# A change to a kernel

A Trainium2 kernel in Tile. Each change is traced through the code before it is run; then its result is given, and at the end why.

## The inputs

From the reference program:

~~~python
kernel_name = 'mk_conv_preact_d2_conv_nchw192_5630f3'
~~~

The reference program's inputs, by name, type and shape:

~~~text
x: float32 [4, 192, 128, 128]
L0_conv_conv1_w: float32 [48, 192]
L0_conv_mag_s_w: float32 [16, 16, 3, 3]
L0_conv_mag_s_b: float32 [16]
L0_conv_mag_f_w: float32 [16, 16]
L0_conv_mag_f_b: float32 [16]
L0_conv_mag_w: float32 [16, 16]
L0_conv_mag_b: float32 [16]
L0_conv_pha_w: float32 [16, 16]
L0_conv_pha_b: float32 [16]
L0_conv_conv_0_w: float32 [16, 16]
L0_conv_conv_0_b: float32 [16]
L0_conv_conv_1_w: float32 [16, 16]
L0_conv_conv_1_b: float32 [16]
L0_conv_conv2_w: float32 [192, 48]
L1_conv_ln_g: float32 [192]
L1_conv_ln_b: float32 [192]
L1_conv_in_proj_w: float32 [768, 192]
L1_conv_conv_w: float32 [384, 1, 4]
L1_conv_conv_b: float32 [384]
L1_conv_x_proj_w: float32 [44, 384]
L1_conv_dt_proj_w: float32 [384, 12]
L1_conv_dt_proj_b: float32 [384]
L1_conv_A_log: float32 [384, 16]
L1_conv_Dp: float32 [384]
L1_conv_out_proj_w: float32 [192, 384]
~~~

## The kernel

This version passes the check below.

~~~python
import math
from contextlib import ExitStack
import numpy as np
import concourse.bass as bass
import concourse.tile as tile
from concourse import mybir
from concourse.masks import make_identity
F32 = mybir.dt.float32
I32 = mybir.dt.int32
AF = mybir.ActivationFunctionType
ALU = mybir.AluOpType
PSUM = bass.MemoryType.PSUM
DRAM = bass.MemoryType.DRAM
S = 128
C = 192
CH = 96
GROUP = 6
NC = 16
L = S // 2 + 1
LO, HI = 19, 109
WIN = HI - LO
DI = 384
NJ = DI // 128
NS = 16
RANK = 12
T = 512
ROWS = 8
PIECE = ROWS * S
NPIECE = S // ROWS
TWO_PI_HI = 6.28125
TWO_PI_MID = 0.0019350051879882812
TWO_PI_LO = 2.0 * math.pi - TWO_PI_HI - TWO_PI_MID
ROUND = 12582912.0
PI_F32 = 3.1415925
def _bc(ap, axis, n):
    a = ap.unsqueeze(axis)
    shape = list(a.shape)
    shape[axis] = n
    return a.to_broadcast(shape)
def _group_stats(nc, small, psum, g_ones, mv, out, eps):
    ps = psum.tile([CH, 512], F32, name="ps")
    nc.tensor.matmul(ps[:, 0:2], g_ones, mv[:, :, 0], start=True, stop=True)
    nc.vector.tensor_scalar(out[:, :, 0], ps[:, 0:2], 1.0 / GROUP, None, ALU.mult)
    d = small.tile([CH, 2], F32, name="gs_d")
    nc.vector.tensor_sub(d, mv[:, :, 0], out[:, :, 0])
    nc.vector.tensor_mul(d, d, d)
    nc.vector.tensor_add(d, d, mv[:, :, 1])
    ps2 = psum.tile([CH, 512], F32, name="ps")
    nc.tensor.matmul(ps2[:, 0:2], g_ones, d, start=True, stop=True)
    v = small.tile([CH, 2], F32, name="gs_v")
    nc.vector.tensor_scalar(v, ps2[:, 0:2], 1.0 / GROUP, eps, ALU.mult, ALU.add)
    nc.scalar.activation(v, v, AF.Sqrt)
    nc.vector.reciprocal(out[:, :, 1], v)
def _polar(nc, pool, re, im, n):
    def tmp():
        return pool.tile([128, NC * L], F32, name="u")[:, 0:n]
    mag, b = tmp(), tmp()
    nc.scalar.activation(mag, re, AF.Square)
    nc.scalar.activation(b, im, AF.Square)
    nc.gpsimd.tensor_add(mag, mag, b)
    nc.scalar.activation(mag, mag, AF.Sqrt)
    ax, ay, big, pha = b, tmp(), tmp(), tmp()
    nc.scalar.activation(ax, re, AF.Abs)
    nc.scalar.activation(ay, im, AF.Abs)
    nc.vector.tensor_tensor(big, ax, ay, ALU.max)
    nc.vector.tensor_scalar(big, big, 1e-37, None, ALU.max)
    nc.vector.tensor_tensor(pha, ax, ay, ALU.min)
    nc.vector.reciprocal(big, big)
    nc.vector.tensor_mul(pha, pha, big)
    nc.vector.tensor_tensor(ax, ay, ax, ALU.is_gt)
    nc.scalar.activation(pha, pha, AF.Arctan)
    nc.vector.tensor_scalar(ay, pha, -1.0, math.pi / 2, ALU.mult, ALU.add)
    nc.vector.copy_predicated(pha, ax.bitcast(I32), ay)
    nc.vector.tensor_scalar(ax, re, 0.0, None, ALU.is_lt)
    nc.vector.tensor_scalar(ay, pha, -1.0, math.pi, ALU.mult, ALU.add)
    nc.vector.copy_predicated(pha, ax.bitcast(I32), ay)
    nc.vector.scalar_tensor_tensor(
        pha.bitcast(I32), im.bitcast(I32), -2147483648, pha.bitcast(I32),
        ALU.bitwise_and, ALU.bitwise_or,
    )
    return mag, pha
def _from_polar(nc, pool, half_pi, mag, pha, n):
    def tmp():
        return pool.tile([128, NC * L], F32, name="u")[:, 0:n]
    k, co = tmp(), tmp()
    nc.vector.tensor_scalar(k, pha, 1.0 / (2.0 * math.pi), ROUND, ALU.mult, ALU.add)
    nc.vector.tensor_scalar(k, k, -ROUND, None, ALU.add)
    for part in (TWO_PI_HI, TWO_PI_MID, TWO_PI_LO):
        nc.vector.scalar_tensor_tensor(pha, k, -part, pha, ALU.mult, ALU.add)
    nc.vector.tensor_scalar(pha, pha, PI_F32, -PI_F32, ALU.min, ALU.max)
    nc.scalar.activation(co, pha, AF.Abs)
    nc.scalar.activation(co, co, AF.Sin, bias=half_pi, scale=-1.0)
    nc.scalar.activation(pha, pha, AF.Sin)
    nc.vector.tensor_mul(pha, pha, mag)
    nc.vector.tensor_mul(mag, co, mag)
    return mag, pha
def layer0(tc, x, xmid, st2, w):
    nc = tc.nc
    B = x.shape[0]
    with ExitStack() as ctx:
        def pool(name, bufs, **kw):
            return ctx.enter_context(tc.tile_pool(name=name, bufs=bufs, **kw))
        cp = pool("l0c", 1)
        dram = pool("l0d", 2, space=DRAM)
        xp = pool("l0x", 5)
        xnp = pool("l0n", 2)
        sp = pool("l0s", 2)
        imp = pool("l0i", 2)
        zp = pool("l0z", 2)
        up = pool("l0u", 10)
        qp = pool("l0q", 1)
        psA = pool("l0p", 4, space=PSUM)
        psB = pool("l0r", 2, space=PSUM)
        def const(name):
            src = w[name]
            t = cp.tile(list(src.shape), F32, name="c_" + name)
            nc.sync.dma_start(out=t, in_=src)
            return t
        g_ones, w1T, w2T, c0T, c0b = (const(k) for k in ("g_ones", "w1T", "w2T", "c0T", "c0b"))
        bd, bdb, rm = const("bd"), const("bdb"), const("rowmask")
        fr_cat, fr_lhs, fi_cat = const("fr_cat"), const("fr_lhs"), const("fi_cat")
        rf_cat, rf_lhs, ri_cat, ri_out = (const(k) for k in ("rf_cat", "rf_lhs", "ri_cat", "ri_out"))
        half_pi = cp.tile([128, 1], F32, name="half_pi")
        nc.vector.memset(half_pi, math.pi / 2)
        magC = cp.tile([128, 18, WIN + 2], F32, name="magC")
        nc.vector.memset(magC, 0.0)
        dmag = []
        zrow = cp.tile([1, S], F32, name="zrow")
        nc.vector.memset(zrow, 0.0)
        for i in range(min(2, B)):
            d = dram.tile([NC * S + 2, S], F32, name=f"dmag{i}", bufs=1)
            nc.sync.dma_start(out=d[0:1, :], in_=zrow)
            nc.sync.dma_start(out=d[NC * S + 1 : NC * S + 2, :], in_=zrow)
            dmag.append(d)
        def split(v):
            return v.rearrange("(t p) f -> p t f", p=CH)
        def load(b, p):
            xt = xp.tile([CH, 2, PIECE], F32, name="xt")
            src = x[b].rearrange("c h w -> c (h w)")[:, p * PIECE : (p + 1) * PIECE]
            nc.sync.dma_start(out=xt, in_=split(src))
            return xt
        def bn(st, p, xt):
            for t in range(2):
                for q in range(PIECE // 512):
                    nc.vector.bn_stats(
                        st[:, t, p * (PIECE // 512) + q, :], xt[:, t, q * 512 : (q + 1) * 512]
                    )
        def bn_done(st, out):
            mv = sp.tile([CH, 2, 2], F32, name="mv")
            for t in range(2):
                nc.vector.bn_aggr(mv[:, t, :], st[:, t, :, :])
            _group_stats(nc, sp, psA, g_ones, mv, out, 1e-5)
        def normalized(xt, gst):
            xn = xnp.tile([CH, 2, PIECE], F32, name="xn")
            for t in range(2):
                nc.vector.tensor_scalar(
                    xn[:, t, :], xt[:, t, :], gst[:, t, 0:1], gst[:, t, 1:2],
                    ALU.subtract, ALU.mult,
                )
            return xn
        def analyse(xT, c0, cat, lhs, nl, g):
            z = zp.tile([128, 2, 4, S], F32, name="z")[:, :, :, 0:nl]
            for q in range(2):
                ps = psA.tile([128, 512], F32, name="ps")
                v = ps[:, 0 : 4 * nl].rearrange("p (c r l) -> p c r l", c=2, r=2)
                for cc in range(2):
                    nc.tensor.matmul(
                        v[:, cc].rearrange("p r l -> p (r l)"), xT[:, c0 + 4 * g + 2 * q + cc, :],
                        cat, start=True, stop=True,
                    )
                nc.scalar.copy(z[:, :, 2 * q : 2 * q + 2, :], v.rearrange("p c r l -> p r c l"))
            out = []
            for first, second in ((0, 2), (1, 0)):
                ps = psA.tile([128, 512], F32, name="ps")
                v = ps[:, 0 : 4 * nl].rearrange("p (c l) -> p c l", c=4)
                nc.tensor.matmul(v, lhs[:, first, :], z[:, 0], start=True, stop=False)
                nc.tensor.matmul(v, lhs[:, second, :], z[:, 1], start=False, stop=True)
                out.append(ps[:, 0 : 4 * nl])
            return out
        def spectrum(xT, c0, cat, lhs, nl, groups):
            n = 4 * nl * len(groups)
            re = up.tile([128, NC * L], F32, name="u")[:, 0:n]
            im = up.tile([128, NC * L], F32, name="u")[:, 0:n]
            for i, g in enumerate(groups):
                pr, pi = analyse(xT, c0, cat, lhs, nl, g)
                at = slice(4 * nl * i, 4 * nl * (i + 1))
                nc.scalar.copy(re[:, at], pr)
                nc.vector.tensor_scalar(im[:, at], pi, 0.0, None, ALU.add)
                yield
            return _polar(nc, up, re, im, n)
        def by_row(d, c0, nch):
            return d[c0 * S : (c0 + nch) * S, :].rearrange("(c k) l -> k c l", k=S)
        def linear(i, rhs, n):
            ps = psA.tile([128, 512], F32, name="ps")
            nc.tensor.matmul(ps[:, 0:n], bd[:, i, :], rhs, start=True, stop=True)
            return ps[:, 0:n]
        def analysis(b, got):
            st = sp.tile([CH, 2, NPIECE * (PIECE // 512), 6], F32, name="st")
            for p in range(NPIECE):
                bn(st, p, load(b, p))
                yield
            gst = sp.tile([CH, 2, 2], F32, name="gst")
            bn_done(st, gst)
            xT = imp.tile([128, 2 * NC, S], F32, name="img")
            for p in range(NPIECE):
                xn = normalized(load(b, p), gst)
                ps = psA.tile([128, 512], F32, name="ps")
                v = ps[:, 0 : ROWS * 2 * NC].rearrange("p (r c) -> p r c", r=ROWS)
                for r in range(ROWS):
                    for t in range(2):
                        nc.tensor.matmul(
                            v[:, r, :], xn[:, t, r * S : (r + 1) * S], w1T[:, t, NC:],
                            start=t == 0, stop=t == 1,
                        )
                nc.any.tensor_copy(
                    xT[:, :, p * ROWS : (p + 1) * ROWS], v.rearrange("p r c -> p c r")
                )
                yield
            got.update(gst=gst, xT=xT)
        def branches(b, got):
            xT = got["xT"]
            dm = dmag[b % len(dmag)]
            dp = dram.tile([NC * S, S], F32, name="dp")
            for half in range(2):
                mag, pha = yield from spectrum(
                    xT, 0, fr_cat, fr_lhs, S, (2 * half, 2 * half + 1)
                )
                for src, dst in ((mag, dm[1 : NC * S + 1, :]), (pha, dp)):
                    nc.sync.dma_start(
                        out=by_row(dst, 8 * half, 8), in_=src.rearrange("k (c l) -> k c l", c=8)
                    )
            dh = [dram.tile([NC * S, L], F32, name=f"dh{i}") for i in range(2)]
            polar = yield from spectrum(xT, NC, rf_cat, rf_lhs, L, range(4))
            for src, dst in zip(polar, dh):
                nc.sync.dma_start(
                    out=by_row(dst, 0, NC), in_=src.rearrange("k (c l) -> k c l", c=NC)
                )
            magQ = qp.tile([128, 18, S], F32, name="magQ")
            nc.sync.dma_start(
                out=magQ[:, 1:17, :], in_=dm[1 : NC * S + 1, :].rearrange("(p r) l -> p r l", r=16)
            )
            nc.sync.dma_start(
                out=magQ[:, 0:1, :], in_=dm[0 : NC * S, :].rearrange("(p r) l -> p r l", r=16)[:, 0:1, :]
            )
            nc.sync.dma_start(
                out=magQ[:, 17:18, :],
                in_=dm[2 : NC * S + 2, :].rearrange("(p r) l -> p r l", r=16)[:, 15:16, :],
            )
            nc.vector.tensor_tensor(
                magC[:, :, 1 : WIN + 1], magQ[:, :, LO:HI], _bc(rm[:, 0, :], 2, WIN), ALU.mult
            )
            nc.vector.tensor_tensor(
                magQ[:, 1:17, LO:HI], magQ[:, 1:17, LO:HI], _bc(rm[:, 1, 1:17], 2, WIN), ALU.mult
            )
            df = [dram.tile([NC * S, S], F32, name=f"df{i}") for i in range(2)]
            dpv = dp.rearrange("(p r) l -> p (r l)", r=16)
            for half in range(2):
                n = 8 * S
                mo = up.tile([128, NC * L], F32, name="u")[:, 0:n]
                po = up.tile([128, NC * L], F32, name="u")[:, 0:n]
                ph = up.tile([128, NC * L], F32, name="u")[:, 0:n]
                nc.sync.dma_start(out=ph, in_=dpv[:, half * n : (half + 1) * n])
                for q in range(2):
                    r0 = 8 * half + 4 * q
                    at = slice(512 * q, 512 * (q + 1))
                    psf = linear(9, magQ[:, 1 + r0 : 5 + r0, :], 512)
                    pss = psA.tile([128, 512], F32, name="ps")
                    v = pss[:, 0 : 4 * WIN].rearrange("p (r l) -> p r l", r=4)
                    for tap in range(9):
                        i, j = divmod(tap, 3)
                        nc.tensor.matmul(
                            v, bd[:, tap, :], magC[:, r0 + i : r0 + i + 4, j : j + WIN],
                            start=tap == 0, stop=tap == 8,
                        )
                    f = zp.tile([128, 4, S], F32, name="f")
                    s = zp.tile([128, 4, WIN], F32, name="s")
                    nc.scalar.activation(
                        f, psf.rearrange("p (r l) -> p r l", r=4), AF.Identity, bias=bdb[:, 1:2]
                    )
                    fc = f[:, :, LO:HI]
                    rows = slice(1 + r0, 5 + r0)
                    nc.vector.tensor_tensor(fc, fc, _bc(rm[:, 1, rows], 2, WIN), ALU.mult)
                    nc.vector.scalar_tensor_tensor(
                        s, v, bdb[:, 0:1], _bc(rm[:, 0, rows], 2, WIN), ALU.add, ALU.mult
                    )
                    nc.vector.tensor_add(fc, fc, s)
                    nc.scalar.activation(
                        mo[:, at], linear(10, f, 512), AF.Identity, bias=bdb[:, 2:3]
                    )
                    nc.scalar.activation(
                        po[:, at], linear(11, ph[:, at], 512), AF.Identity, bias=bdb[:, 3:4]
                    )
                    yield
                for src, dst in zip(_from_polar(nc, up, half_pi, mo, po, n), df):
                    nc.sync.dma_start(
                        out=dst.rearrange("(p r) l -> p (r l)", r=16)[:, half * n : (half + 1) * n],
                        in_=src,
                    )
            n = NC * L
            di = [dram.tile([NC * S, L], F32, name=f"di{i}") for i in range(2)]
            inner = []
            for src in dh:
                t = up.tile([128, NC * L], F32, name="u")
                nc.sync.dma_start(out=t, in_=src.rearrange("(p r) l -> p (r l)", r=16))
                for q in range(4):
                    at = slice(4 * L * q, 4 * L * (q + 1))
                    nc.scalar.activation(
                        t[:, at], linear(12, t[:, at], 4 * L), AF.Identity, bias=bdb[:, 4:5]
                    )
                inner.append(t)
                yield
            for src, dst in zip(_from_polar(nc, up, half_pi, *inner, n), di):
                nc.sync.dma_start(out=dst.rearrange("(p r) l -> p (r l)", r=16), in_=src)
            img = imp.tile([128, 2 * NC, S], F32, name="img")
            for half in range(2):
                fq = [up.tile([128, NC * L], F32, name="u")[:, 0 : 8 * S] for _ in range(2)]
                fq = [t.rearrange("k (c l) -> k c l", c=8) for t in fq]
                for t, src in zip(fq, df):
                    nc.sync.dma_start(out=t, in_=by_row(src, 8 * half, 8))
                for q in range(4):
                    z = zp.tile([128, 2, 2, S], F32, name="zi")
                    ps = psA.tile([128, 512], F32, name="ps")
                    v = ps.rearrange("p (c r l) -> p c r l", c=2, r=2)
                    for cc in range(2):
                        for r in range(2):
                            nc.tensor.matmul(
                                v[:, cc], fq[r][:, 2 * q + cc, :], fi_cat[:, r], start=r == 0, stop=r == 1
                            )
                    nc.scalar.copy(z, v)
                    ps = psA.tile([128, 512], F32, name="ps")
                    v = ps.rearrange("p (c r l) -> p c r l", c=2, r=2)
                    for cc in range(2):
                        for r in range(2):
                            nc.tensor.matmul(
                                v[:, cc], z[:, cc, r, :], fi_cat[:, r], start=r == 0, stop=r == 1
                            )
                    sq = zp.tile([128, 2, 2, S], F32, name="sq")
                    nc.scalar.activation(sq, v, AF.Square)
                    c = 8 * half + 2 * q
                    nc.gpsimd.tensor_add(img[:, c : c + 2, :], sq[:, :, 0, :], sq[:, :, 1, :])
                    yield
            nc.scalar.activation(img[:, 0:NC, :], img[:, 0:NC, :], AF.Sqrt)
            hq = [up.tile([128, NC * L], F32, name="u") for _ in range(2)]
            hq = [t.rearrange("k (c l) -> k c l", c=NC) for t in hq]
            for t, src in zip(hq, di):
                nc.sync.dma_start(out=t, in_=by_row(src, 0, NC))
            for q in range(4):
                po4 = psA.tile([128, 512], F32, name="ps")
                for e in range(2):
                    z = zp.tile([128, 2, 2, S], F32, name="zi")
                    ps = psA.tile([128, 512], F32, name="ps")
                    v = ps.rearrange("p (c r l) -> p c r l", c=2, r=2)
                    for cc in range(2):
                        for r in range(2):
                            nc.tensor.matmul(
                                v[0:L, cc], hq[r][:, 4 * q + 2 * e + cc, :], ri_cat[:, r],
                                start=r == 0, stop=r == 1,
                            )
                    nc.scalar.copy(z[0:L], v[0:L])
                    for cc in range(2):
                        for r in range(2):
                            at = slice((2 * e + cc) * S, (2 * e + cc + 1) * S)
                            nc.tensor.matmul(
                                po4[:, at], z[0:L, cc, r, :], ri_out[:, r, :], start=r == 0, stop=r == 1
                            )
                nc.vector.tensor_copy(
                    img[:, NC + 4 * q : NC + 4 * q + 4, :], po4.rearrange("p (c l) -> p c l", c=4)
                )
                yield
            dimg = dram.tile([2 * NC, S, S], F32, name="dimg")
            nc.sync.dma_start(out=dimg.rearrange("c h w -> h c w"), in_=img)
            got.update(dimg=dimg)
        def synthesis(b, got):
            gst, dimg = got["gst"], got["dimg"]
            st = sp.tile([CH, 2, NPIECE * (PIECE // 512), 6], F32, name="st")
            dflat = dimg.rearrange("c h w -> c (h w)")
            for p in range(NPIECE):
                xt = load(b, p)
                xn = normalized(xt, gst)
                cat = qp.tile([3 * NC, PIECE], F32, name="cat", bufs=2)
                nc.sync.dma_start(out=cat[NC:, :], in_=dflat[:, p * PIECE : (p + 1) * PIECE])
                x0 = qp.tile([NC, PIECE], F32, name="x0", bufs=2)
                for q in range(PIECE // 512):
                    at = slice(q * 512, (q + 1) * 512)
                    ps = psA.tile([128, 512], F32, name="ps")
                    for t in range(2):
                        nc.tensor.matmul(
                            ps[0:NC], w1T[:, t, 0:NC], xn[:, t, at], start=t == 0, stop=t == 1
                        )
                    nc.scalar.copy(x0[:, at], ps[0:NC])
                    ps = psA.tile([128, 512], F32, name="ps")
                    nc.tensor.matmul(ps[0:NC], c0T, x0[:, at], start=True, stop=True)
                    nc.scalar.activation(cat[0:NC, at], ps[0:NC], AF.Identity, bias=c0b)
                    pr = psB.tile([CH, 2, 512], F32, name="pr")
                    for t in range(2):
                        nc.tensor.matmul(
                            pr[:, t, :], w2T[:, t * CH : (t + 1) * CH], cat[:, at], start=True, stop=True
                        )
                    nc.vector.tensor_add(xt[:, :, at], xt[:, :, at], pr)
                bn(st, p, xt)
                nc.gpsimd.dma_start(
                    out=split(xmid[b][:, p * PIECE : (p + 1) * PIECE]), in_=xt
                )
            bn_done(st, st2[:, b])
        got = [{} for _ in range(B)]
        for _ in analysis(0, got[0]):
            pass
        for b in range(B):
            ahead = analysis(b + 1, got[b + 1]) if b + 1 < B else iter(())
            for _ in branches(b, got[b]):
                next(ahead, None)
            for _ in ahead:
                pass
            synthesis(b, got[b])
def layer1(tc, xmid, out, st2, w, n_tok=S * S):
    nc = tc.nc
    B = len(xmid)
    NCHUNK = n_tok // T
    G = 2
    LEAD, LAG = 5, 3
    with ExitStack() as ctx:
        def pool(name, bufs, **kw):
            return ctx.enter_context(tc.tile_pool(name=name, bufs=bufs, **kw))
        cp = pool("l1c", 1)
        dram = pool("l1d", 3, space=DRAM)
        xp = pool("l1x", 3)
        lp = pool("l1l", 1)
        jp = pool("l1j", 4)
        tp = pool("l1t", 2)
        bcp = pool("l1b", NS // G)
        scp = pool("l1s", 4)
        op = pool("l1o", 1)
        ps1 = pool("l1p", 3, space=PSUM)
        psd = pool("l1q", 1, space=PSUM)
        psa = pool("l1a", 3, space=PSUM)
        psy = pool("l1y", 1, space=PSUM)
        def const(name):
            src = w[name]
            t = cp.tile(list(src.shape), F32, name="c_" + name)
            nc.sync.dma_start(out=t, in_=src)
            return t
        wiT, ln_g, ln_b, xpT, dtT, dtb = (const(k) for k in ("wiT", "ln_g", "ln_b", "xpT", "dtT", "dtb"))
        cw, cb, dp, woT, A = (const(k) for k in ("cw", "cb", "dp", "woT", "A_log"))
        ident = cp.tile([128, 128], F32, name="ident")
        make_identity(nc, ident)
        ones = cp.tile([128, CH], F32, name="ones")
        nc.vector.memset(ones, 1.0)
        eps = cp.tile([128, 1], F32, name="eps")
        nc.vector.memset(eps, 1e-5)
        nmr = cp.tile([CH, B, 2], F32, name="nmr")
        nc.vector.scalar_tensor_tensor(
            nmr, st2[:, :, :, 0], -1.0, st2[:, :, :, 1], ALU.mult, ALU.mult
        )
        bxz = cp.tile([128, 2 * NJ], F32, name="bxz")
        ps = ps1.tile([128, 512], F32, name="ps")
        for m in range(2 * NJ):
            for t in range(2):
                nc.tensor.matmul(
                    ps[:, m : m + 1], wiT[:, t, m * 128 : (m + 1) * 128], ln_b[:, t : t + 1],
                    start=t == 0, stop=t == 1,
                )
        nc.vector.tensor_copy(bxz, ps[:, 0 : 2 * NJ])
        for t in range(2):
            nc.vector.tensor_scalar(wiT[:, t, :], wiT[:, t, :], ln_g[:, t : t + 1], None, ALU.mult)
        nc.scalar.activation(A, A, AF.Exp)
        nc.vector.tensor_scalar(A, A, -1.0, None, ALU.mult)
        dcw = cp.tile([128, NJ, 4, 128], F32, name="dcw")
        ddp = cp.tile([128, NJ, 128], F32, name="ddp")
        for j in range(NJ):
            for k in range(4):
                nc.vector.tensor_scalar(dcw[:, j, k, :], ident, cw[:, j, k : k + 1], None, ALU.mult)
            nc.vector.tensor_scalar(ddp[:, j, :], ident, dp[:, j : j + 1], None, ALU.mult)
        halo = cp.tile([128, NJ, 3], F32, name="halo")
        last = {}
        def psum():
            return ps1.tile([128, 512], F32, name="ps")
        total = B * NCHUNK
        NG = NS // G
        NGR = NJ * NG
        got = [{} for _ in range(total)]
        def load_x(i):
            b, ch = divmod(i, NCHUNK)
            xm = xp.tile([CH, 2, T], F32, name="xm")
            nc.sync.dma_start(
                out=xm, in_=xmid[b][:, ch * T : (ch + 1) * T].rearrange("(t p) f -> p t f", p=CH)
            )
            got[i]["xm"] = xm
        def front(i):
            b, ch = divmod(i, NCHUNK)
            g = got[i]
            xm = g["xm"]
            s = lp.tile([CH, 2, T], F32, name="s")
            for t in range(2):
                nc.scalar.activation(
                    s[:, t, :], xm[:, t, :], AF.Identity,
                    bias=nmr[:, b, t : t + 1], scale=st2[:, b, t, 1:2],
                )
            yield
            mu = psum()
            for t in range(2):
                nc.tensor.matmul(mu[0:CH], ones[0:CH, :], s[:, t, :], start=t == 0, stop=t == 1)
            yield
            nc.vector.scalar_tensor_tensor(
                s, _bc(mu[0:CH], 1, 2), -1.0 / C, s, ALU.mult, ALU.add
            )
            yield
            sq = lp.tile([CH, 2, T], F32, name="sq")
            nc.scalar.activation(sq, s, AF.Square)
            yield
            var = psum()
            for q in range(4):
                for t in range(2):
                    nc.tensor.matmul(
                        var[:, q : q + 1], sq[:, t, q * 128 : (q + 1) * 128], ones[0:CH, 0:1],
                        start=t == 0, stop=t == 1,
                    )
            yield
            rs = tp.tile([128, 4], F32, name="rs")
            nc.scalar.activation(rs, var[:, 0:4], AF.Sqrt, bias=eps, scale=1.0 / C)
            yield
            nc.vector.reciprocal(rs, rs)
            dg = lp.tile([128, 4, 128], F32, name="dg")
            nc.vector.tensor_tensor(dg, _bc(ident, 1, 4), _bc(rs, 2, 128), ALU.mult)
            yield
            rb = psum()
            for q in range(4):
                nc.tensor.matmul(
                    rb[0:CH, q * 128 : (q + 1) * 128], ones, dg[:, q, :], start=True, stop=True
                )
            yield
            nc.vector.tensor_tensor(s, s, _bc(rb[0:CH], 1, 2), ALU.mult)
            yield
            def in_proj(m):
                pp = psum()
                for t in range(2):
                    nc.tensor.matmul(
                        pp, wiT[:, t, m * 128 : (m + 1) * 128], s[:, t, :], start=t == 0, stop=t == 1
                    )
                return pp
            xs = lp.tile([128, NJ, T + 3], F32, name="xs")
            if ch == 0:
                nc.gpsimd.memset(xs[:, :, 0:3], 0.0)
            else:
                nc.gpsimd.tensor_copy(xs[:, :, 0:3], halo)
            for j in range(NJ):
                pp = in_proj(j)
                yield
                nc.scalar.activation(xs[:, j, 3:], pp, AF.Identity, bias=bxz[:, j : j + 1])
            nc.gpsimd.tensor_copy(halo, xs[:, :, T : T + 3])
            def conv(j, pc, half):
                for k in (2 * half, 2 * half + 1):
                    nc.tensor.matmul(
                        pc, dcw[:, j, k, :], xs[:, j, k : k + T], start=k == 0, stop=k == 3
                    )
            u = g["u"] = [jp.tile([128, T], F32, name="u", bufs=5) for _ in range(NJ)]
            zs = g["zs"] = [jp.tile([128, T], F32, name="zs", bufs=5) for _ in range(NJ)]
            def silu_u(j, pc):
                nc.scalar.activation(u[j], pc, AF.Silu, bias=cb[:, j : j + 1])
            def silu_z(j, pp):
                nc.scalar.activation(zs[j], pp, AF.Silu, bias=bxz[:, NJ + j : NJ + j + 1])
            z0 = in_proj(NJ)
            yield
            z1 = in_proj(NJ + 1)
            yield
            silu_z(0, z0)
            silu_z(1, z1)
            c = []
            for j in range(NJ):
                if j == 2:
                    silu_u(0, c[0])
                    silu_u(1, c[1])
                c.append(psum())
                conv(j, c[j], 0)
                yield
                conv(j, c[j], 1)
                yield
            z2 = in_proj(NJ + 2)
            yield
            silu_u(2, c[2])
            silu_z(2, z2)
            yield
            px = psum()
            for j in range(NJ):
                nc.tensor.matmul(
                    px[0 : RANK + 2 * NS], xpT[:, j, :], u[j], start=j == 0, stop=j == NJ - 1
                )
            yield
            xd = tp.tile([RANK + 2 * NS, T], F32, name="xd")
            nc.scalar.copy(xd, px[0 : RANK + 2 * NS])
            dbc = g["dbc"] = dram.tile([2, NS, T], F32, name="dbc")
            nc.sync.dma_start(out=dbc.rearrange("a s t -> (a s) t"), in_=xd[RANK:, :])
            yield
            dt = g["dt"] = [jp.tile([128, T], F32, name="dt") for _ in range(NJ)]
            dtu = g["dtu"] = [jp.tile([128, T], F32, name="dtu") for _ in range(NJ)]
            def dt_proj(j):
                pd = psum()
                nc.tensor.matmul(
                    pd, dtT[:, j * 128 : (j + 1) * 128], xd[0:RANK, :], start=True, stop=True
                )
                return pd
            def softplus(j, pd):
                nc.scalar.activation(dt[j], pd, AF.Softplus, bias=dtb[:, j : j + 1])
            d = [dt_proj(0), dt_proj(1)]
            yield
            d.append(dt_proj(2))
            yield
            for j in range(NJ):
                softplus(j, d[j])
            yield
            for j in range(NJ):
                nc.vector.tensor_mul(dtu[j], dt[j], u[j])
        def load_bc(i, sg):
            t = bcp.tile([128, 2, G, T], F32, name="bc")
            nc.sync.dma_start(
                out=t, in_=got[i]["dbc"][:, sg * G : (sg + 1) * G, :].partition_broadcast(128)
            )
            got[i]["bc", sg] = t
        def inputs(n, k):
            g = got[n]
            j, sg = divmod(k, NG)
            if sg == 0:
                g["dp"] = psd.tile([128, T], F32, name="dp")
                nc.scalar.copy(g["dp"], g["dtu"][j])
            db = scp.tile([128, G, T], F32, name="db")
            if 2 * k % 5 < 2:
                nc.gpsimd.tensor_tensor(db, _bc(g["dtu"][j], 1, G), g["bc", sg][:, 0], ALU.mult)
            else:
                nc.vector.tensor_tensor(db, _bc(g["dp"], 1, G), g["bc", sg][:, 0], ALU.mult)
            g["db", k] = db
        states = [(n, k, q) for n in range(total) for k in range(NGR) for q in range(G)]
        das = {}
        def decay(at):
            if at < len(states):
                n, k, q = states[at]
                j, sg = divmod(k, NG)
                st = sg * G + q
                das[at] = psa.tile([128, T], F32, name="da")
                nc.scalar.activation(das[at], got[n]["dt"][j], AF.Exp, scale=A[:, j, st : st + 1])
        def scans(pos, n, k):
            g = got[n]
            j, sg = divmod(k, NG)
            ch = n % NCHUNK
            if k == 0:
                g["carry"] = tp.tile([128, NJ, NS], F32, name="carry")
                g["before"], last["carry"] = last.get("carry"), g["carry"]
            db = g.pop(("db", k))
            h = scp.tile([128, G, T], F32, name="h", bufs=3)
            for q in range(G):
                st = sg * G + q
                nc.vector.tensor_tensor_scan(
                    h[:, q, :], das.pop(G * pos + q), db[:, q, :],
                    0.0 if ch == 0 else g["before"][:, j, st : st + 1], ALU.mult, ALU.add,
                )
                decay(G * pos + q + 3)
            nc.scalar.copy(g["carry"][:, j, sg * G : (sg + 1) * G], h[:, :, T - 1])
            hc = scp.tile([128, G, T], F32, name="hc")
            nc.gpsimd.tensor_tensor(hc, h, g["bc", sg][:, 1], ALU.mult)
            g["hc", k] = hc
        def sums(n, k):
            g = got[n]
            j, sg = divmod(k, NG)
            if sg == 0:
                g["py", j] = psy.tile([128, T], F32, name="py")
            py, hc = g["py", j], g.pop(("hc", k))
            for q in range(G):
                nc.tensor.matmul(py, ident, hc[:, q, :], start=sg == 0 and q == 0, stop=False)
            if sg == NG - 1:
                nc.tensor.matmul(py, ddp[:, j, :], g["u"][j], start=False, stop=True)
        def gate(n, j):
            g = got[n]
            yg = g["yg", j] = op.tile([128, T], F32, name="yg", bufs=3)
            nc.vector.tensor_mul(yg, g["py", j], g["zs"][j])
        def finish(n):
            b, ch = divmod(n, NCHUNK)
            g = got[n]
            o = op.tile([CH, 2, T], F32, name="o")
            for t in range(2):
                po = psum()
                for j in range(NJ):
                    nc.tensor.matmul(
                        po[0:CH], woT[:, j, t * CH : (t + 1) * CH], g["yg", j],
                        start=j == 0, stop=j == NJ - 1,
                    )
                yield
                nc.vector.tensor_add(o[:, t, :], po[0:CH], g["xm"][:, t, :])
            nc.sync.dma_start(
                out=out[b][:, ch * T : (ch + 1) * T].rearrange("(t p) f -> p t f", p=CH), in_=o
            )
            got[n] = None
        order = [(n, k) for n in range(total) for k in range(NGR)]
        with tc.manual_schedule():
            load_x(0)
            if total > 1:
                load_x(1)
            for _ in front(0):
                pass
            for sg in range(NG):
                load_bc(0, sg)
            for pos in range(2):
                inputs(*order[pos])
            for at in range(3):
                decay(at)
            ahead = front(1) if total > 1 else iter(())
            for _ in range(LEAD):
                next(ahead, None)
            tail = iter(())
            for pos, (n, k) in enumerate(order):
                j, sg = divmod(k, NG)
                if k == NGR - LEAD:
                    for _ in ahead:
                        pass
                    ahead = front(n + 2) if n + 2 < total else iter(())
                if k in (4, 5, 6):
                    next(tail, None)
                next(ahead, None)
                if pos + 2 < len(order):
                    inputs(*order[pos + 2])
                if sg == LAG and pos > LAG:
                    m, q = order[pos - LAG - 1]
                    gate(m, q // NG)
                    if q == NGR - 1:
                        tail = finish(m)
                scans(pos, n, k)
                if pos >= LAG:
                    sums(*order[pos - LAG])
                if k == NGR - 10 and n + 2 < total:
                    load_x(n + 2)
                if k >= NGR - LEAD and n + 1 < total:
                    load_bc(n + 1, k - (NGR - LEAD))
                if k < NG - LEAD and n:
                    load_bc(n, k + LEAD)
            for at in order[-LAG:]:
                sums(*at)
            gate(total - 1, NJ - 1)
            for _ in finish(total - 1):
                pass
def _transforms():
    n = S
    def conv(a, k):
        m = a.shape[-1] + k.shape[0] - 1
        return np.fft.ifft(np.fft.fft(a, n=m, axis=-1) * np.fft.fft(k, n=m))
    def fractional(f):
        a = 0.5
        alpha = a * math.pi / 2
        y = np.zeros((len(f), 2 * n - 1), complex)
        y[:, ::2] = f
        fi = conv(y, np.sinc(np.arange(-(2 * n - 3), 2 * n - 2) / 2.0))[:, 2 * n - 3 : 4 * n - 4]
        fi = np.pad(fi, ((0, 0), (n - 1, n - 1)))
        k = np.arange(-2 * n + 2, 2 * n - 1)
        chirp = np.exp(-1j * math.pi / n * math.tan(alpha / 2) / 4 * k**2)
        c = math.pi / n / math.sin(alpha) / 4
        m = np.arange(-(4 * n - 4), 4 * n - 3)
        r = conv(chirp * fi, np.exp(1j * c * m**2))[:, 4 * n - 4 : 8 * n - 7]
        r = chirp * r * math.sqrt(c / math.pi)
        return np.exp(-1j * (1 - a) * math.pi / 4) * r[:, n - 1 : 3 * n - 2 : 2]
    eye = np.eye(n)
    order = (np.arange(n) + n // 2) % n
    back = np.argsort(order)
    centred = (np.fft.ifft(eye[:, order], axis=-1) * math.sqrt(n))[:, back]
    fT = fractional(eye)
    gT = fractional(centred)
    k = np.outer(np.arange(n), np.arange(n)) % n
    co, si = np.cos(2 * np.pi * np.arange(n) / n), np.sin(2 * np.pi * np.arange(n) / n)
    co[[n // 4, 3 * n // 4]] = 0.0
    si[[0, n // 2]] = 0.0
    co, si = co[k], si[k]
    twice = np.full((L, 1), 2.0)
    twice[[0, L - 1]] = 1.0
    def both(re, im):
        return np.stack([np.concatenate([re, im], 1), np.concatenate([-im, re], 1)], 1)
    got = {
        "fr_cat": np.concatenate([fT.real, fT.imag], 1),
        "fr_lhs": np.stack([fT.real, fT.imag, -fT.imag], 1),
        "fi_cat": both(gT.real, gT.imag),
        "rf_cat": np.concatenate([co[:, :L], -si[:, :L]], 1),
        "rf_lhs": np.stack([co, -si, si], 1),
        "ri_cat": both(co / n, si / n),
        "ri_out": np.stack([twice * co[:L] / n, -twice * si[:L] / n], 1),
    }
    rows = np.arange(8)[:, None] * 16 - 1 + np.arange(18)[None]
    inside = ((rows >= LO) & (rows < HI)).astype(np.float32)
    got["rowmask"] = np.tile(np.stack([inside, 1 - inside], 1), (NC, 1, 1))
    c = np.arange(CH) // GROUP
    got["g_ones"] = c[:, None] == c[None]
    return {k: np.ascontiguousarray(v, np.float32) for k, v in got.items()}
def _laid_out(i):
    f = {k.removeprefix("L0_conv_").removeprefix("L1_conv_"): np.asarray(v) for k, v in i.items()}
    def by_half(a):
        return np.swapaxes(a.reshape(2, CH, *a.shape[1:]), 0, 1)
    def by_tile(a):
        return np.swapaxes(a.reshape(NJ, 128, *a.shape[1:]), 0, 1)
    taps = [f["mag_s_w"][:, :, r, c] for r in range(3) for c in range(3)]
    mats = taps + [f["mag_f_w"], f["mag_w"], f["pha_w"], f["conv_1_w"]]
    bd = np.zeros((NC, 8, len(mats), NC, 8), np.float32)
    for m, a in enumerate(mats):
        for blk in range(8):
            bd[:, blk, m, :, blk] = a.T
    biases = [f[k] for k in ("mag_s_b", "mag_f_b", "mag_b", "pha_b", "conv_1_b")]
    got = {
        "x": f["x"],
        "w1T": by_half(f["conv1_w"].T),
        "w2T": f["conv2_w"].T,
        "c0T": f["conv_0_w"].T,
        "c0b": f["conv_0_b"][:, None],
        "bd": bd.reshape(128, len(mats), 128),
        "bdb": np.stack([np.repeat(b, 8) for b in biases], 1),
        "wiT": by_half(f["in_proj_w"].T),
        "ln_g": by_half(f["ln_g"]),
        "ln_b": by_half(f["ln_b"]),
        "xpT": by_tile(f["x_proj_w"].T),
        "dtT": f["dt_proj_w"].T,
        "dtb": by_tile(f["dt_proj_b"]),
        "cw": by_tile(f["conv_w"][:, 0, :]),
        "cb": by_tile(f["conv_b"]),
        "dp": by_tile(f["Dp"]),
        "woT": by_tile(f["out_proj_w"].T),
        "A_log": by_tile(f["A_log"]),
    }
    return {k: np.ascontiguousarray(v) for k, v in got.items()}
def program(tc, x, out, w):
    B = x.shape[0]
    with (
        tc.tile_pool(name="keep", bufs=1) as keep,
        tc.tile_pool(name="mid", bufs=1, space=DRAM) as mid,
    ):
        st2 = keep.tile([CH, B, 2, 2], F32, name="st2")
        xmid = [mid.tile([C, S * S], F32, name=f"xmid{b}") for b in range(B)]
        layer0(tc, x, xmid, st2, w)
        layer1(tc, xmid, [out[b].rearrange("c h w -> c (h w)") for b in range(B)], st2, w)
def kernel(**inputs):
    import concourse.bacc as bacc
    from concourse.bass_utils import run_bass_kernel_spmd
    nc = bacc.Bacc("TRN2", target_bir_lowering=False, num_devices=1)
    arrays, aps = {}, {}
    for name, a in {**_laid_out(inputs), **_transforms()}.items():
        arrays[f"in_{name}"] = a
        aps[name] = nc.dram_tensor(f"in_{name}", a.shape, mybir.dt.from_np(a.dtype), kind="ExternalInput").ap()
    out = nc.dram_tensor("out_0", aps["x"].shape, F32, kind="ExternalOutput").ap()
    with tile.TileContext(nc) as tc:
        program(tc, aps["x"], out, aps)
    r = run_bass_kernel_spmd(nc, [arrays], core_ids=[0])
    return r.results[0]["out_0"]
~~~

## The check

Each version is built for the chip and then run in the instruction-level simulator with its race detector on. The run must end, and the outputs must be finite and agree with the reference within bounds. A version can fail by a data race, a semaphore race, a deadlock, NaN or inf, wrong values, a read of memory that it has not written, or a refusal by the build. The simulator fills memory that was never written with NaN and refuses most reads of bytes that still belong to an earlier tile. Tile gives a tile its slot at its first write; tiles of one tag take their slots in the order in which the code first writes them, while other ready work may be reordered; a deadlock over slots is found when the kernel is built. The race detector takes semaphore waits and drains, with what follows from them, as order. Queue order serves between TensorE's matmuls and transposes, except in the row-tile case below; on another engine it does not order a compute instruction's write after an earlier compute instruction's read, whatever the distance. It also counts as data races, when nothing orders them, two engines on one PSUM bank and 32-partition quadrant, reads included; two matmuls from different row tiles of one tiling mode into one bank and quadrant; and two Pool instructions in which different Q7 cores both read or both write the same 16 partitions, the cores being counted from each operand's start partition. A wait on an engine's compute instruction covers its earlier compute instructions. Most reads of SBUF or PSUM bytes last written under another tensor's name are refused, padding included.

## Change 1, to the kernel above

~~~diff
--- before.py
+++ after.py
@@ -417,7 +417,7 @@
     B = len(xmid)
     NCHUNK = n_tok // T
     G = 2
-    LEAD, LAG = 5, 3
+    LAG, FRONT, BCL = 3, 14, 5
     with ExitStack() as ctx:
         def pool(name, bufs, **kw):
             return ctx.enter_context(tc.tile_pool(name=name, bufs=bufs, **kw))
@@ -504,7 +504,8 @@
                 s, _bc(mu[0:CH], 1, 2), -1.0 / C, s, ALU.mult, ALU.add
             )
             yield
-            sq = lp.tile([CH, 2, T], F32, name="sq")
+            wide = lp.tile([128, 2, T], F32, name="wide")
+            sq = wide[0:CH]
             nc.scalar.activation(sq, s, AF.Square)
             yield
             var = psum()
@@ -515,11 +516,11 @@
                         start=t == 0, stop=t == 1,
                     )
             yield
-            rs = tp.tile([128, 4], F32, name="rs")
-            nc.scalar.activation(rs, var[:, 0:4], AF.Sqrt, bias=eps, scale=1.0 / C)
-            yield
-            nc.vector.reciprocal(rs, rs)
-            dg = lp.tile([128, 4, 128], F32, name="dg")
+            nc.scalar.activation(var[:, 4:8], var[:, 0:4], AF.Sqrt, bias=eps, scale=1.0 / C)
+            yield
+            rs = var[:, 8:12]
+            nc.vector.reciprocal(rs, var[:, 4:8])
+            dg = wide[:, 0, :].rearrange("p (q t) -> p q t", q=4)
             nc.vector.tensor_tensor(dg, _bc(ident, 1, 4), _bc(rs, 2, 128), ALU.mult)
             yield
             rb = psum()
@@ -552,11 +553,12 @@
                     nc.tensor.matmul(
                         pc, dcw[:, j, k, :], xs[:, j, k : k + T], start=k == 0, stop=k == 3
                     )
-            u = g["u"] = [jp.tile([128, T], F32, name="u", bufs=5) for _ in range(NJ)]
-            zs = g["zs"] = [jp.tile([128, T], F32, name="zs", bufs=5) for _ in range(NJ)]
+            u, zs = g["u"], g["zs"] = {}, {}
             def silu_u(j, pc):
+                u[j] = jp.tile([128, T], F32, name="u", bufs=5)
                 nc.scalar.activation(u[j], pc, AF.Silu, bias=cb[:, j : j + 1])
             def silu_z(j, pp):
+                zs[j] = jp.tile([128, T], F32, name="zs", bufs=6)
                 nc.scalar.activation(zs[j], pp, AF.Silu, bias=bxz[:, NJ + j : NJ + j + 1])
             z0 = in_proj(NJ)
             yield
@@ -590,39 +592,40 @@
             dbc = g["dbc"] = dram.tile([2, NS, T], F32, name="dbc")
             nc.sync.dma_start(out=dbc.rearrange("a s t -> (a s) t"), in_=xd[RANK:, :])
             yield
-            dt = g["dt"] = [jp.tile([128, T], F32, name="dt") for _ in range(NJ)]
-            dtu = g["dtu"] = [jp.tile([128, T], F32, name="dtu") for _ in range(NJ)]
+            dt, dtu = g["dt"], g["dtu"] = {}, {}
             def dt_proj(j):
                 pd = psum()
                 nc.tensor.matmul(
                     pd, dtT[:, j * 128 : (j + 1) * 128], xd[0:RANK, :], start=True, stop=True
                 )
                 return pd
-            def softplus(j, pd):
-                nc.scalar.activation(dt[j], pd, AF.Softplus, bias=dtb[:, j : j + 1])
             d = [dt_proj(0), dt_proj(1)]
             yield
             d.append(dt_proj(2))
             yield
             for j in range(NJ):
-                softplus(j, d[j])
+                dt[j] = jp.tile([128, T], F32, name="dt")
+                nc.scalar.activation(dt[j], d[j], AF.Softplus, bias=dtb[:, j : j + 1])
+            yield
             yield
             for j in range(NJ):
-                nc.vector.tensor_mul(dtu[j], dt[j], u[j])
+                dtu[j] = jp.tile([128, T], F32, name="dtu")
+                nc.gpsimd.tensor_tensor(dtu[j], dt[j], u[j], ALU.mult)
         def load_bc(i, sg):
             t = bcp.tile([128, 2, G, T], F32, name="bc")
             nc.sync.dma_start(
                 out=t, in_=got[i]["dbc"][:, sg * G : (sg + 1) * G, :].partition_broadcast(128)
             )
             got[i]["bc", sg] = t
+        def dtu_copy(n, j):
+            g = got[n]
+            g["dp"] = psd.tile([128, T], F32, name="dp")
+            nc.scalar.copy(g["dp"], g["dtu"][j])
         def inputs(n, k):
             g = got[n]
             j, sg = divmod(k, NG)
-            if sg == 0:
-                g["dp"] = psd.tile([128, T], F32, name="dp")
-                nc.scalar.copy(g["dp"], g["dtu"][j])
             db = scp.tile([128, G, T], F32, name="db")
-            if 2 * k % 5 < 2:
+            if sg in (2, 6, 7):
                 nc.gpsimd.tensor_tensor(db, _bc(g["dtu"][j], 1, G), g["bc", sg][:, 0], ALU.mult)
             else:
                 nc.vector.tensor_tensor(db, _bc(g["dp"], 1, G), g["bc", sg][:, 0], ALU.mult)
@@ -660,16 +663,33 @@
             g = got[n]
             j, sg = divmod(k, NG)
             if sg == 0:
-                g["py", j] = psy.tile([128, T], F32, name="py")
+                g["py", j] = psy.tile([128, T // 128, 128], F32, name="py")
             py, hc = g["py", j], g.pop(("hc", k))
             for q in range(G):
-                nc.tensor.matmul(py, ident, hc[:, q, :], start=sg == 0 and q == 0, stop=False)
-            if sg == NG - 1:
-                nc.tensor.matmul(py, ddp[:, j, :], g["u"][j], start=False, stop=True)
+                for blk in range(T // 128):
+                    first = sg == 0 and q == 0 and blk == 0
+                    nc.tensor.matmul(
+                        py[:, blk, :], hc[:, q, blk * 128 : (blk + 1) * 128], ident, start=first,
+                        stop=sg == NG - 1 and q == G - 1 and blk == T // 128 - 1,
+                        is_transpose=True, skip_group_check=True,
+                    )
+        def evacuate(n, j):
+            g = got[n]
+            yt = g["yt", j] = op.tile([128, T // 128, 128], F32, name="yt")
+            nc.scalar.copy(yt, g["py", j])
+        def turn(n, j):
+            g = got[n]
+            pf = g["pf", j] = psum()
+            nc.tensor.matmul(pf, ddp[:, j, :], g["u"][j], start=True, stop=True)
+            for blk in range(T // 128):
+                nc.tensor.matmul(
+                    pf[:, blk * 128 : (blk + 1) * 128], g["yt", j][:, blk, :], ident, start=False,
+                    stop=blk == T // 128 - 1, is_transpose=True, skip_group_check=True,
+                )
         def gate(n, j):
             g = got[n]
             yg = g["yg", j] = op.tile([128, T], F32, name="yg", bufs=3)
-            nc.vector.tensor_mul(yg, g["py", j], g["zs"][j])
+            nc.vector.tensor_mul(yg, g["pf", j], g["zs"][j])
         def finish(n):
             b, ch = divmod(n, NCHUNK)
             g = got[n]
@@ -688,49 +708,68 @@
             )
             got[n] = None
         order = [(n, k) for n in range(total) for k in range(NGR)]
+        fronts = []
+        def start_front(n):
+            if n < total:
+                fronts.append(front(n))
+        def step_fronts():
+            for f in list(fronts):
+                if next(f, f) is f:
+                    fronts.remove(f)
         with tc.manual_schedule():
-            load_x(0)
-            if total > 1:
-                load_x(1)
+            for i in range(min(2, total)):
+                load_x(i)
             for _ in front(0):
                 pass
             for sg in range(NG):
                 load_bc(0, sg)
+            dtu_copy(0, 0)
             for pos in range(2):
                 inputs(*order[pos])
             for at in range(3):
                 decay(at)
-            ahead = front(1) if total > 1 else iter(())
-            for _ in range(LEAD):
-                next(ahead, None)
+            start_front(1)
+            for _ in range(NGR - FRONT):
+                step_fronts()
             tail = iter(())
             for pos, (n, k) in enumerate(order):
                 j, sg = divmod(k, NG)
-                if k == NGR - LEAD:
-                    for _ in ahead:
-                        pass
-                    ahead = front(n + 2) if n + 2 < total else iter(())
-                if k in (4, 5, 6):
+                if k == FRONT:
+                    start_front(n + 2)
+                if k == NGR - 4 and n + 1 < total:
+                    assert len(fronts) == (n + 2 < total), fronts
+                if k in (6, 7, 8):
                     next(tail, None)
-                next(ahead, None)
-                if pos + 2 < len(order):
-                    inputs(*order[pos + 2])
-                if sg == LAG and pos > LAG:
-                    m, q = order[pos - LAG - 1]
+                if pos >= LAG:
+                    sums(*order[pos - LAG])
+                if sg == NG - 4 and pos + 4 < len(order):
+                    m, q = order[pos + 4]
+                    dtu_copy(m, q // NG)
+                if sg == 4 and pos >= NG:
+                    m, q = order[pos - 5]
+                    turn(m, q // NG)
+                if sg == 5 and pos >= NG:
+                    m, q = order[pos - 5 - 1]
                     gate(m, q // NG)
                     if q == NGR - 1:
                         tail = finish(m)
+                step_fronts()
+                if pos + 2 < len(order):
+                    inputs(*order[pos + 2])
                 scans(pos, n, k)
-                if pos >= LAG:
-                    sums(*order[pos - LAG])
-                if k == NGR - 10 and n + 2 < total:
+                if sg == 2 and pos >= NG:
+                    m, q = order[pos - 3]
+                    evacuate(m, q // NG)
+                if k == FRONT - 5 and n + 2 < total:
                     load_x(n + 2)
-                if k >= NGR - LEAD and n + 1 < total:
-                    load_bc(n + 1, k - (NGR - LEAD))
-                if k < NG - LEAD and n:
-                    load_bc(n, k + LEAD)
+                if k >= NGR - BCL and n + 1 < total:
+                    load_bc(n + 1, k - (NGR - BCL))
+                if k < NG - BCL and n:
+                    load_bc(n, k + BCL)
             for at in order[-LAG:]:
                 sums(*at)
+            evacuate(total - 1, NJ - 1)
+            turn(total - 1, NJ - 1)
             gate(total - 1, NJ - 1)
             for _ in finish(total - 1):
                 pass
~~~

### Trace

1. Hunks, in order.
 - `LEAD` is replaced by `FRONT=14, BCL=5`.
 - `sq` and `dg` share the new tile `wide` (pool `l1l`, 1 buf).
 - `rs` moves into columns 4:12 of the PSUM tile `var`.
 - `u`/`zs` become dicts made at use, `zs` with 6 bufs; `dt`/`dtu` likewise. `dtu` moves to Pool and one yield is added.
 - `dtu_copy` leaves `inputs`; Pool takes `sg in (2, 6, 7)`.
 - `sums` becomes transposes into `py`. `evacuate` writes `yt` (1 buf), `turn` writes `pf` (tag `ps`, 3 bufs), and `gate` reads `pf`.
 - The loop runs two fronts through a list.

2. Front yields: 9 up to the scaled `s`, 3 in_proj, 2 z, 6 conv, then 21 (z2), 22 (silu), 23 (px), 24 (xd), 25 and 26 (d), 27, 28. Call 29 ends it. A front starts at k=14, makes calls 1..10 by k=23, then call 11+k in the next chunk. It ends at k=18. The assert at k=20 therefore sees only front(n+2), or an empty list near the end: `len(fronts) == (n + 2 < total)` holds. The preamble's `NGR - FRONT` = 10 calls agree.

3. `wide`: ACT writes partitions 0..95, PE reads them for `var`, then DVE writes all 128 rows of `[:, 0, :]` as `dg` before the `rb` matmuls read it. Every byte read has been written under the same tile name, and the dependencies are tracked by Tile. Closes.

4. `var`: PE writes 0:4, ACT reads 0:4 and writes 4:8, DVE reads 4:8 and writes 8:12. Dtypes are 4-byte, as the Trainium skill's PSUM page requires for these writers. `dg` takes one PSUM input (`rs`) and one SBUF input (`ident`), so the one-PSUM-input limit holds. The engines follow one another by data dependence in that bank.

5. Does `sums` still add 16 states? The first transpose has start=True at sg=0, q=0, blk=0 and clears the bank's bits; blocks 1..3 find clear bits and overwrite; later states must add. The Trainium skill's PSUM page says that 1- and 2-byte transposes never accumulate. These are fp32; the page notes that an fp32 transpose did set the bits, and its "never adds" is confined to the narrow ones. Adding is thus expected, though not stated outright. `out = in.T @ identity` gives py[t, blk, p] = hc[p, t], and `turn` gives back [p, t]. Its matmul `ddp, u, start=True` sets all 512 columns and the transposes with start=False add to them. The D·u term is kept, once.

6. `py` (1 buf): sums(sg=7) runs at the next j's sg=2; `evacuate` in that iteration uses `order[pos - 3]`, the same item. A new `py` starts at sg=3. `yt` is written at sg=2 and read at sg=4. `gate` uses pos-6 at sg=5, again the sg=7 item. The tail calls evacuate, turn and gate for the last j after its sums. Closes.

7. `dp` (1 buf): the copy for j+1 comes at sg=4. Readers of the old one are DVE inputs for sg 0,1,3,4,5; sg=5 is issued at iteration sg=3, and sg 6,7 read `dtu` on Pool. For the next chunk, dtu_copy is at k=20 and `dtu` was written at k=18. Closes. All Pool operands start at partition 0, so core ranges agree.

8. `zs`: z0,z1 of n+1 come at k=4. Live are one of n-1 (gated at k=5), three of n and two new: 6 of 6. z2 at k=11: three plus three. `dt` at k=16: dt[2] plus three = 4. dt[1]'s last decay, index 31, is issued at pos 14. `dtu` at k=18: one plus three = 4. `xm`: load at k=9, and finish of n-1 ends at k=8. All fit.

9. `u` (5): u0,u1 at k=8 make 5. u2 comes at call 22, k=11, as a sixth, while u[0] of n is last read by `turn` at k=12. Is that a cycle? ACT would wait at silu_u2 for PE's turn. That turn needs `yt` (ACT, k=10, earlier), sums(9) before it (scan 9, with decays issued by k=8), and a `ps` slot: c2 and z2 hold two, and the finish tiles were released at k=8, so the third is free. py for sums(8) needs the evacuate of k=10, also earlier on ACT. Nothing ahead of `turn` on PE needs ACT work after silu_u2. It is a stall across engines and no dependency cycle.

10. `ps` (3): k=6 holds c0, po, c1; k=7 the same count; k=4 holds z0, z1, pf, then silu_z frees two before c0. At k=15 front(n+1) writes d2 (d0, d1, d2 live), then front(n+2) call 2 asks for `mu`: four. The release is softplus on ACT at k=16. ACT ahead of it has the decays and carry copy of k=15, which need DVE scans 14 and 15; their inputs come from DVE/Pool, and hc(15)'s slot comes from sums(11) at k=14, before `mu` on PE. dt slots are free (step 8). No cycle again: PE waits and ACT proceeds. Only a builder that took slots in one global code order would refuse steps 9 and 10; how `manual_schedule` treats that is not printed.

11. Overlapping fronts in the one-buf pool: `s` is rewritten at k=14, while z2's in_proj read it at k=10. `wide` and `xs` are used by one front at a time. Closes.

12. SBUF per partition in layer1, padded to 32 B: constants with small B about 19744; xp 12288; lp 4096+4096+6208 = 14400; jp 19×2048 = 38912; tp 4096+384 = 4480; bc 65536; scp 45056; op 4096+6144+2048 = 12288. Total 212704, against about 212,800 (about 208 KiB). It fits by about 100 bytes. PSUM remains 3+1+3+1 = 8 banks.

13. Weighing: no uninitialised read, illegal operand or wrong index appears. The foremost risk is the slot waits of steps 9 and 10, ending in a build-time deadlock if slots follow global code order; then fp32 transpose accumulation; then the space margin. The riskiest new access is the sixth `u`, closed by `turn` depending only on earlier ACT work. The forecast is a pass.

Verdict before the run: it passes the check (chance of passing: 67 in 100).

### Result

The version passed the check. It also gave the right result on a Trainium2 chip.

## Why change 1 passed

A near version deadlocked:

~~~text
DeadlockException: Deadlock detected!
Tile zs_7495 (needed by I-7496, InstActivation from kernel.py::561) is waiting for a slot of tag 'zs' (without tag= or offset=, a tile's tag is its name) of pool 'l1j' (bufs=5); all of that tag's slots are held by zs_7121, zs_7123, zs_7149, zs_7322, zs_7324.
If the tiles on a line above must be live at the same time, raise bufs= for their tag or give some of them another tag.
  line 877, in kernel: with tile.TileContext(nc) as tc:
~~~

From that version to this one:

~~~diff
--- before.py
+++ after.py
@@ -505,5 +505,6 @@
             )
             yield
-            sq = lp.tile([CH, 2, T], F32, name="sq")
+            wide = lp.tile([128, 2, T], F32, name="wide")
+            sq = wide[0:CH]
             nc.scalar.activation(sq, s, AF.Square)
             yield
@@ -520,5 +521,5 @@
             rs = var[:, 8:12]
             nc.vector.reciprocal(rs, var[:, 4:8])
-            dg = lp.tile([128, 4, 128], F32, name="dg")
+            dg = wide[:, 0, :].rearrange("p (q t) -> p q t", q=4)
             nc.vector.tensor_tensor(dg, _bc(ident, 1, 4), _bc(rs, 2, 128), ALU.mult)
             yield
@@ -558,5 +559,5 @@
                 nc.scalar.activation(u[j], pc, AF.Silu, bias=cb[:, j : j + 1])
             def silu_z(j, pp):
-                zs[j] = jp.tile([128, T], F32, name="zs", bufs=5)
+                zs[j] = jp.tile([128, T], F32, name="zs", bufs=6)
                 nc.scalar.activation(zs[j], pp, AF.Silu, bias=bxz[:, NJ + j : NJ + j + 1])
             z0 = in_proj(NJ)
@@ -680,5 +681,5 @@
             g = got[n]
             pf = g["pf", j] = psum()
-            nc.tensor.matmul(pf, ddp[:, j, :], g["u"][j], start=True, stop=False)
+            nc.tensor.matmul(pf, ddp[:, j, :], g["u"][j], start=True, stop=True)
             for blk in range(T // 128):
                 nc.tensor.matmul(
@@ -748,7 +749,4 @@
                     m, q = order[pos - 5]
                     turn(m, q // NG)
-                step_fronts()
-                if pos + 2 < len(order):
-                    inputs(*order[pos + 2])
                 if sg == 5 and pos >= NG:
                     m, q = order[pos - 5 - 1]
@@ -756,4 +754,7 @@
                     if q == NGR - 1:
                         tail = finish(m)
+                step_fronts()
+                if pos + 2 < len(order):
+                    inputs(*order[pos + 2])
                 scans(pos, n, k)
                 if sg == 2 and pos >= NG:
~~~

The easiest place to break is the sixth `zs`. With `FRONT` = 14 the next chunk's front makes call 11+k in iteration k. `silu_z(2, z2)`, in call 22, therefore lands at k=11, while `gate` of the current chunk's j=0 comes only at k=13 (`if sg == 5`). At k=11 three `zs` of chunk n and three of n+1 are live.

The near version had `bufs=5`. Its message lists five held tiles and the waiting `zs_7495`, which fits this count; that they are three of n and two of n+1 is likely, as no chunk is named. ACT waits there. The `gate` that would free a slot stands behind the scan of k=12 on DVE, and that scan needs state 25's `decay`, issued on ACT after `silu_z`. That closes the cycle.

`name="zs", bufs=6` removes the wait. The slot is paid for by laying `dg` in `wide`, which saves 2048 bytes, exactly one `zs`; without it the total would be about 214752 bytes against about 212,800 (not run).

In the old kernel five sufficed: call 6+k put `silu_z(2)` at k=16, after the gate at k=11. The rule is the message's: live tiles of a tag need that many slots, unless the release can run first.

The trace in hindsight. The forecast was right. Step 8 decided it, counting "three plus three" `zs` at k=11 against `bufs=6`. Step 13 named the sixth `u` as the riskiest; it is a wait, but `turn` at k=12 needs only earlier ACT work, whereas the near version shows that `zs` with five slots is the case that locks. The pass settles the builder's treatment of the waits in steps 9 and 10, which rested on unprinted `manual_schedule` behaviour, and shows that the layout of step 12 fits; it does not confirm the figure of about 100 bytes. Step 5 left fp32 transpose accumulation unstated; the simulator accepts it, and the separate correct chip run supports it on trn2.

To carry over. When a change starts the next chunk's work earlier or reads a tile later, recount the live tiles of each tag at the new meeting point, and for any shortage follow the releasing instruction's engine queue back to see whether it needs work behind the waiting one.
